# A change to a kernel

A Trainium2 kernel in raw Bass. Each change is traced through the code before it is run; then its result is given, and at the end why.

## The reference

~~~python
import numpy as np
import jax
import jax.numpy as jnp
def _softmax(x, axis=-1):
    return jax.nn.softmax(x, axis=axis)
def _gelu(x):
    return jax.nn.gelu(x, approximate=True)
def _silu(x):
    return jax.nn.silu(x)
def _sigmoid(x):
    return jax.nn.sigmoid(x)
def _layernorm(x, axis=-1, eps=1e-05):
    m = jnp.mean(x, axis=axis, keepdims=True)
    v = jnp.var(x, axis=axis, keepdims=True)
    return (x - m) / jnp.sqrt(v + eps)
def _scatter_add(tgt, idx, src, axis=0):
    return tgt.at[idx].add(src)
def _segment_sum(src, seg, n):
    return jax.ops.segment_sum(src, seg, n)
kernel_name = 'mk_adaln_ffn_d1_seqx_r4_7113fd'
def setup_inputs(seed: int=0):
    np.random.seed(seed)
    _w = jnp.asarray
    def _rec_inputs():
        import jax
        import jax.numpy as jnp
        _rk = jax.random.key(seed)
        x = -0.000125 + 0.9999 * jax.random.normal(jax.random.fold_in(_rk, 1), (128, 64, 256), jnp.float32)
        _lenS = 64 - jax.random.randint(jax.random.fold_in(_rk, 7), (128,), 0, max(1, 64 // 4) + 1, jnp.int32)
        _lenS2 = 64 - jax.random.randint(jax.random.fold_in(_rk, 8), (128,), 0, max(1, 64 // 4) + 1, jnp.int32)
        cond_1024 = -0.00493535 + 1.00056 * jax.random.normal(jax.random.fold_in(_rk, 11), (128, 256), jnp.float32)
        return (x, cond_1024)
    x, cond_1024 = _rec_inputs()
    def _L0_cond_setup():
        import jax, jax.numpy as jnp
        import numpy as np
        import math
        N, T, D, H = (64, 128, 256, 256)
        key = jax.random.key(seed)
        k1, k2, k3, k4 = jax.random.split(key, 4)
        x = jax.random.normal(k1, (N, T, D), dtype=jnp.float32)
        h0 = jax.random.normal(k2, (N, H), dtype=jnp.float32)
        Wx = jax.random.normal(k3, (D, H), dtype=jnp.float32) / math.sqrt(D)
        Wh = jax.random.normal(k4, (H, H), dtype=jnp.float32) / math.sqrt(H)
        b = jnp.zeros((H,), dtype=jnp.float32)
        return {'x': x, 'h0': h0, 'Wx': Wx, 'Wh': Wh, 'b': b}
    _L0_cond_all = _L0_cond_setup()
    _L0_cond_in = {k: v for k, v in _L0_cond_all.items() if k in ('Wx', 'Wh', 'b')}
    del _L0_cond_all
    def _L0_ffn_setup():
        import jax, jax.numpy as jnp
        import numpy as np
        B, S, D, E = (2, 512, 256, 8)
        key = jax.random.key(seed)
        ks = jax.random.split(key, 5)
        x = jax.random.normal(ks[0], (B, S, D), dtype=jnp.float32)
        router_w = jax.random.normal(ks[1], (E, D), dtype=jnp.float32) * 0.02
        router_b = jnp.zeros((E,), dtype=jnp.float32)
        expert_w = jax.random.normal(ks[2], (E, D, D), dtype=jnp.float32) * 0.02
        expert_b = jnp.zeros((E, D), dtype=jnp.float32)
        return {'x': x, 'router_w': router_w, 'router_b': router_b, 'expert_w': expert_w, 'expert_b': expert_b}
    _L0_ffn_all = _L0_ffn_setup()
    _L0_ffn_in = {k: v for k, v in _L0_ffn_all.items() if k in ('router_w', 'router_b', 'expert_w', 'expert_b')}
    del _L0_ffn_all
    return {'x': x, 'cond_1024': cond_1024, 'L0_cond_Wx': _L0_cond_in['Wx'], 'L0_cond_Wh': _L0_cond_in['Wh'], 'L0_cond_b': _L0_cond_in['b'], 'L0_ffn_router_w': _L0_ffn_in['router_w'], 'L0_ffn_router_b': _L0_ffn_in['router_b'], 'L0_ffn_expert_w': _L0_ffn_in['expert_w'], 'L0_ffn_expert_b': _L0_ffn_in['expert_b']}
def reference(x, cond_1024, L0_cond_Wx, L0_cond_Wh, L0_cond_b, L0_ffn_router_w, L0_ffn_router_b, L0_ffn_expert_w, L0_ffn_expert_b):
    import jax
    import jax.numpy as jnp
    def _L0_cond_ref(x, h0, Wx, Wh, b):
        import jax, jax.numpy as jnp
        import numpy as np
        import math
        N, T, D, H = (64, 128, 256, 256)
        xW = jnp.einsum('ntd,dh->nth', x, Wx) + b
        def step(prev_h, xw_t):
            next_h = jnp.tanh(prev_h @ Wh + xw_t)
            return (next_h, next_h)
        _, hs = jax.lax.scan(step, h0, jnp.swapaxes(xW, 0, 1))
        return jnp.swapaxes(hs, 0, 1)
    def _L0_ffn_ref(x, router_w, router_b, expert_w, expert_b):
        import jax, jax.numpy as jnp
        import numpy as np
        B, S, D, E = (2, 512, 256, 8)
        logits = jnp.einsum('bsd,ed->bse', x, router_w) + router_b
        probs = jax.nn.softmax(logits, axis=-1)
        weights = jnp.max(probs, axis=-1)
        top1 = jnp.argmax(probs, axis=-1)
        y_all = jnp.einsum('bsd,eod->bseo', x, expert_w) + expert_b
        y = jnp.take_along_axis(y_all, top1[:, :, None, None], axis=2)[:, :, 0, :]
        out = y * weights[:, :, None]
        return out
    x = x + _L0_ffn_ref(_L0_cond_ref(x, cond_1024, L0_cond_Wx, L0_cond_Wh, L0_cond_b), L0_ffn_router_w, L0_ffn_router_b, L0_ffn_expert_w, L0_ffn_expert_b)
    return x
_drawn_inputs = setup_inputs
def setup_inputs(seed=0):
    import zlib
    import numpy as np
    out = dict(_drawn_inputs(seed))
    spreads = {'L0_cond_b': (0.0, 0.426),
     'L0_ffn_router_b': (0.0, 0.286),
     'L0_ffn_expert_b': (0.0, 0.457)}
    factors = {'cond_1024': 7.126}
    for name, (base, spread) in spreads.items():
        noise = np.random.default_rng([zlib.crc32(name.encode()), seed]).standard_normal(out[name].shape)
        drawn = base * np.exp(spread * noise) if base else spread * noise
        out[name] = jnp.asarray(drawn.astype(out[name].dtype))
    for name, factor in factors.items():
        out[name] = (out[name] * factor).astype(out[name].dtype)
    return out
~~~

## The kernel

This version passes the check below. Parts that the changes do not touch are left out, as marked.

~~~python
from contextlib import ExitStack
import concourse.bass as bass
from concourse import mybir
F32 = mybir.dt.float32
F32R = mybir.dt.float32r
BF16 = mybir.dt.bfloat16
U32 = mybir.dt.uint32
ALU = mybir.AluOpType
ACT = mybir.ActivationFunctionType
AX = mybir.AxisListType
P = 128
T = 64
D = 256
KC = D // P
E = 8
NTOK = P * T
GS = 4
NG = T // GS
GW = GS * P
NB = 4
NI = NG // NB
CAP = NTOK + P
ROWS = E * CAP
LW = P + E
COL_L, COL_H1, COL_X = P, LW, LW + P
COL_W, COL_ID = COL_X + D, COL_X + D + 1
RW = 2 * D + 16
NT = NTOK // P + E
ROUND = 8388608.0
RB = 8
RP = 4
def later(i):
    return not (isinstance(i, int) and i == 0)
def adaln_moe_kernel(nc, xT, x, cT, Wx, Wh, b, rwT, rb, weT, be, out):
    ctx = ExitStack()
    with ctx:
        def sb(name, shape, dt=F32):
            return ctx.enter_context(nc.sbuf_tensor(name, shape, dt))
        def ps(name, shape, dt=F32):
            return ctx.enter_context(nc.psum_tensor(name, shape, dt))
        def sem(name):
            return ctx.enter_context(nc.semaphore(name))
        srt = nc.dram_tensor("sorted_rows", [ROWS, RW], F32).ap()
        out_rows = out.rearrange("n t d -> (n t) d")
        wx = sb("wx", [P, KC, D])
        wx_hi = sb("wx_hi", [P, KC, D], F32R)
        wx_lo = sb("wx_lo", [P, KC, D], F32R)
        wh = sb("wh", [P, KC, D])
        bias = sb("bias", [P, KC])
        idr = sb("idr", [P, 2 * LW])
        rb_bc = sb("rb_bc", [P, GS, E])
        we = sb("we", [P, KC, E * D])
        we_hi = [sb(f"we_hi{k}", [P, E * D], F32R) for k in range(KC)]
        we_lo = [sb(f"we_lo{k}", [P, E * D], F32R) for k in range(KC)]
        be2 = sb("be2", [2, E * D])
        be_hi = sb("be_hi", [2, E * D], F32R)
        be_t = sb("be_t", [2, E * D])
        be_parts = sb("be_parts", [2, E * D], F32R)
        ones2 = sb("ones2", [2, P], F32R)
        tri = sb("tri", [P, P], BF16)
        ones = sb("ones", [P, P], BF16)
# ... lines 62 to 67 stand in the diff
        x_first = sb("x_first", [P, KC, GW])
        xg = [sb(f"xg{i}", [P, KC, GW]) for i in range(2)]
        x_hi = [sb(f"x_hi{i}", [P, KC, GW], F32R) for i in range(2)]
        x_lo = [sb(f"x_lo{i}", [P, KC, GW], F32R) for i in range(2)]
        h0 = sb("h0", [P, KC, P])
        hT = [sb(f"hT{i}", [P, KC, P]) for i in range(GS)]
        rows = [sb(f"rows{i}", [P, GS, RW]) for i in range(NB)]
        lg = sb("lg", [P, GS, E])
        mx = sb("mx", [P, GS])
        dl = sb("dl", [P, GS, E])
# ... lines 78 to 82 left out
        oh = sb("oh", [P, GS, E], BF16)
        oh_sum = sb("oh_sum", [P, E])
        cum = sb("cum", [P, E], BF16)
        region = sb("region", [P, GS])
        rs = sb("rs", [P, GS, E])
        slot = [sb(f"slot{i}", [P, GS], U32) for i in range(NB)]
        filler = sb("filler", [P, RW])
        frac = sb("frac", [P, E])
        scan = [sb(f"scan{i}", [P, E // 2 + E]) for i in range(4)]
        cex = sb("cex", [P, E])
# ... lines 93 to 98 stand in the diff
        tile_cols = sb("tile_cols", [P, 2])
        tab = sb("tab", [2, NT], U32)
        tile_in = [sb(f"tile_in{i}", [P, RW]) for i in range(RB)]
        tile_id = [sb(f"tile_id{i}", [P, 1], U32) for i in range(RB)]
        tile_out = [sb(f"tile_out{i}", [P, D]) for i in range(RB)]
        hs_hi = [sb(f"hs_hi{i}", [P, KC, P], F32R) for i in range(RP)]
        hs_lo = [sb(f"hs_lo{i}", [P, KC, P], F32R) for i in range(RP)]
        pre = [[ps(f"pre{i}{j}", [P, GW]) for j in range(KC)] for i in range(2)]
        ptr = [ps(f"ptr{i}", [P, 512]) for i in range(2)]
# ... lines 108 to 117 stand in the diff
        wx_in = sem("wx_in")
        wh_in = sem("wh_in")
        b_in = sem("b_in")
        r_in = sem("r_in")
        be_in = sem("be_in")
        x_first_in = sem("x_first_in")
        x_rest_in = sem("x_rest_in")
        we_in = sem("we_in")
        xg_in = [sem(f"xg_in{i}") for i in range(2)]
        xn_in = [sem(f"xn_in{i}") for i in range(NB)]
# ... lines 128 to 132 left out
        w_ready = sem("w_ready")
        split_ready = sem("split_ready")
        wx_done = sem("wx_done")
        pre_ready = sem("pre_ready")
        h_ready = sem("h_ready")
        tr_ready = sem("tr_ready")
        hn_ready = sem("hn_ready")
        d_ready = sem("d_ready")
        e_ready = sem("e_ready")
        oh_ready = sem("oh_ready")
        rank_ready = sem("rank_ready")
        slots_ready = sem("slots_ready")
        scat = [sem(f"scat{i}") for i in range(NB)]
# ... lines 146 to 151 stand in the diff
        h_chain = sem("h_chain")
        tabc_ready = sem("tabc_ready")
        tabp_ready = sem("tabp_ready")
        tab_ready = sem("tab_ready")
        t_in = [sem(f"t_in{i}") for i in range(RB)]
        t_tr = [sem(f"t_tr{i}") for i in range(RP)]
        t_hi = [sem(f"t_hi{i}") for i in range(RP)]
        t_lo = [sem(f"t_lo{i}") for i in range(RP)]
        t_y = [sem(f"t_y{i}") for i in range(RP)]
        t_o = [sem(f"t_o{i}") for i in range(RB)]
        t_out = [sem(f"t_out{i}") for i in range(RB)]
        def routed(i, bs, half):
            g = NB * i + bs
            return (g, 0, GS) if half is None else (g + half, half * GS // 2, GS // 2)
        block = ctx.enter_context(nc.Block())
        def column(eng, n, i, most):
            return nc.values_load_multi_w_load_instructions(
                tab[n:n + 1, bass.ds(i * RB, RB)], engines=[eng.engine], min_val=0, max_val=most,
                skip_runtime_bounds_check_because="the table holds nothing else")[1]
        @block.sync
        def _(sp):
            def load_group(i, bs):
                if later(i) or bs > 2:
                    sp.wait_ge(split_ready, NB * i + bs - 2)
                sp.dma_start(xg[bs % 2][:, :, :].rearrange("p k n -> p (k n)"),
                             xT[NB * i + bs, :, :]).then_inc(xg_in[bs % 2], 16)
            def load_rows(i, bs):
                if later(i):
                    sp.wait_ge(scat[bs], i * (16 * GS))
                sp.dma_start(rows[bs][:, :, COL_X:COL_X + D],
                             x[:, bass.ds((NB * i + bs) * GS, GS), :]).then_inc(xn_in[bs], 16)
            first = xT[0, :, :].rearrange("p (k n) -> p k n", k=KC)
            sp.dma_start(x_first[:, :, 0:P], first[:, :, 0:P]).then_inc(x_first_in, 16)
            sp.dma_start(h0[:, :, :].rearrange("p k n -> p (k n)"), cT).then_inc(wh_in, 16)
            sp.dma_start(x_first[:, :, P:GW], first[:, :, P:GW]).then_inc(x_rest_in, 16)
            load_group(0, 1)
            load_rows(0, 0)
            def body(i):
                for bs in range(0 if later(i) else 2, NB):
                    load_group(i, bs)
                    load_rows(*((i, bs - 1) if bs else (i - 1, NB - 1)))
                    if not later(i):
                        sp.wait_ge(consts, 1)
                        for e in range((bs - 2) * E // 2, (bs - 1) * E // 2):
                            sp.dma_start(srt[e * CAP:e * CAP + P, :], filler[:, :]).then_inc(filled, 16)
            body(0)
            with sp.Fori(1, NI) as i:
                body(i)
            load_rows(NI - 1, NB - 1)
# ... lines 201 to 207 stand in the diff
                    if later(i):
# ... lines 209 to 214 stand in the diff
        def _(pool):
            pool.memset(warm[:, 0:1], 0.0).then_inc(warm_ready, 1)
            pool.memset(idr[:, 0:P], 0.0).then_inc(g_chain, 1)
            pool.memset(idr[:, 2 * LW - P:2 * LW], 0.0).then_inc(g_chain, 1)
            pool.memset(tri[:, :], 1.0).then_inc(g_chain, 1)
            pool.memset(filler[:, :], 0.0).then_inc(g_chain, 1)
            pool.memset(ones[:, :], 1.0)
            pool.memset(ones2[:, :].bitcast(F32), 1.0)
            pool.memset(cum[:, :], 1.0)
            for bs in range(NB):
                pool.memset(rows[bs][:, :, COL_ID + 1:RW], 0.0)
            pool.iota(e_m8[:, :, :], pattern=[[0, GS], [1, E]], base=-E, channel_multiplier=0,
                      allow_small_or_imprecise_dtypes=True)
            pool.iota(pid[:, :], pattern=[[0, 1]], base=0, channel_multiplier=1,
                      allow_small_or_imprecise_dtypes=True)
# ... lines 230 to 235 stand in the diff
            pool.iota(ids[:, :], pattern=[[1, T]], base=0, channel_multiplier=T)
            pool.wait_ge(g_chain, 4)
            pool.iota(filler[:, COL_ID:COL_ID + 1].bitcast(U32), pattern=[[0, 1]], base=NTOK, channel_multiplier=0)
            for at in (0, 2 * LW - P):
                pool.affine_select(out=idr[:, at:at + P], in_=idr[:, at:at + P], compare_op=ALU.not_equal, fill=1.0,
                                   base=0, pattern=[[-1, P]], channel_multiplier=1)
            pool.affine_select(out=tri[:, :], in_=tri[:, :], compare_op=ALU.is_gt, fill=0.0,
                               base=0, pattern=[[1, P]], channel_multiplier=-1).then_inc(consts, 1)
            def scatter(i, bs, half=None):
                r, s0, n = routed(i, bs, half)
                pool.wait_ge(slots_ready, r + 1)
                pool.wait_ge(hn_ready, (NB * i + bs) * GS + s0 + n)
                pool.wait_ge(xn_in[bs], i * 16 + 16)
                pool.sem_inc(pool_go, 1)
                for s in range(s0, s0 + n):
                    pool.indirect_dma_start(
                        out=srt[:, :], out_offset=bass.IndirectOffsetOnAxis(ap=slot[bs][:, s:s + 1], axis=0),
                        in_=rows[bs][:, s, :], in_offset=None).then_inc(scat[bs], 16)
            with pool.Fori(0, NI - 1) as i:
                for bs in range(NB):
                    scatter(i, bs)
            for bs in range(NB - 1):
                scatter(NI - 1, bs)
            for half in range(2):
                scatter(NI - 1, NB - 1, half)
            last_token = pool.to_reg(NTOK - 1)
            with pool.Fori(0, NT // RB) as i:
                for q in range(RB):
                    pool.wait_ge(t_o[q], i + 1)
                    pool.sem_inc(pool_go, 1)
                    pool.indirect_dma_start(
                        out=out_rows, out_offset=bass.IndirectOffsetOnAxis(ap=tile_id[q][:, 0:1], axis=0),
                        in_=tile_out[q][:, :], in_offset=None,
                        bounds_check=last_token, oob_is_err=False).then_inc(t_out[q], 16)
            for q in range(RB):
                pool.wait_ge(t_out[q], 16 * (NT // RB))
        @block.scalar
        def _(act):
# ... lines 274 to 278 left out
            act.dma_start(idr[:, P:P + KC * E], rwT).then_inc(r_in, 16)
            act.dma_start(rb_bc[:, :, :], bass.AP(tensor=rb.tensor, offset=rb.offset,
                                                  ap=[[0, P], [0, GS], [1, E]])).then_inc(r_in, 16)
            act.dma_start(be2[:, :], bass.AP(tensor=be.tensor, offset=be.offset,
                                             ap=[[0, 2], [1, E * D]])).then_inc(be_in, 16)
# ... lines 284 to 291 left out
            def store_h(i, bs, s):
                t = NB * GS * i + GS * bs + s
                if s == 0 and later(i):
                    act.wait_ge(scat[bs], i * (16 * GS))
                act.wait_ge(tr_ready, t + 1)
                nc.scalar.copy(rows[bs][:, s, 0:COL_X], ptr[s % 2][:, 0:COL_X]).then_inc(hn_ready, 1)
            def exps(i, bs, half=None):
                r, s0, n = routed(i, bs, half)
                act.wait_ge(d_ready, r + 1)
                nc.scalar.activation(ex[:, s0:s0 + n, :], dl[:, s0:s0 + n, :], ACT.Exp).then_inc(e_ready, 1)
            def body(i):
                for bs in range(NB):
                    last = (i, bs - 1) if bs else (i - 1, NB - 1)
                    for s in range(GS):
# ... lines 306 to 308 left out
                        elif bs or later(i):
                            store_h(*last, GS - 1)
                        if s == 1 and (bs or later(i)):
                            exps(*last)
            body(0)
            with act.Fori(1, NI) as i:
                body(i)
            exps(NI - 1, NB - 1, 0)
            store_h(NI - 1, NB - 1, GS - 1)
            exps(NI - 1, NB - 1, 1)
            def tiles(i):
                for q in range(RB):
                    qp, n = q % RP, RB // RP * i + q // RP
                    act.wait_ge(t_tr[qp], n + 1)
                    if q >= RP or later(i):
                        act.wait_ge(t_y[qp], n)
                    nc.scalar.copy(hs_hi[qp][:, :, :].rearrange("p k n -> p (k n)"), pt2[qp][:, 0:D]).then_inc(t_hi[qp], 1)
            tiles(0)
            with act.Fori(1, NT // RB) as i:
                tiles(i)
# ... lines 329 to 331 left out
        def _(dve):
            V = nc.vector
            dve.wait_ge(wx_in, 16)
            V.tensor_copy(wx_hi[:, :, :], wx[:, :, :]).then_inc(w_ready, 1)
            dve.wait_ge(w_ready, 1)
            V.tensor_tensor(wx_lo[:, :, :], wx[:, :, :], wx_hi[:, :, :].bitcast(F32), ALU.subtract).then_inc(w_ready, 1)
            def split(i, bs):
# ... lines 339 to 341 left out
                if later(i) or bs > 2:
# ... lines 343 to 345 left out
                V.tensor_tensor(x_lo[ring][:, :, :], xg[ring][:, :, :], x_hi[ring][:, :, :].bitcast(F32),
                                ALU.subtract).then_inc(split_ready, 1)
            def route_choose(i, bs, half=None):
                r, s0, n = routed(i, bs, half)
                c = RK * r
                at = slice(s0, s0 + n)
                def over_e(a):
                    return a[:, at].rearrange("p (s o) -> p s o", o=1).to_broadcast([P, n, E])
                dve.wait_ge(hn_ready, (NB * i + bs) * GS + s0 + n)
                V.tensor_tensor(lg[:, at, :], rows[bs][:, at, COL_L:COL_L + E], rb_bc[:, at, :], ALU.add).then_inc(v_chain, 1)
                dve.wait_ge(v_chain, c + 1)
                V.reduce_max(mx[:, at], lg[:, at, :], AX.X).then_inc(v_chain, 1)
                dve.wait_ge(v_chain, c + 2)
                V.tensor_tensor(dl[:, at, :], lg[:, at, :], over_e(mx), ALU.subtract).then_inc(d_ready, 1)
                dve.wait_ge(d_ready, r + 1)
                V.scalar_tensor_tensor(out=ea[:, at, :], in0=dl[:, at, :], scalar=0.0, in1=e_m8[:, at, :],
                                       op0=ALU.is_ge, op1=ALU.mult).then_inc(v_chain, 1)
                dve.wait_ge(v_chain, c + 3)
                V.tensor_reduce(ei[:, at], ea[:, at, :], AX.X, ALU.min).then_inc(v_chain, 1)
                dve.wait_ge(v_chain, c + 4)
                V.tensor_tensor(oh[:, at, :], e_m8[:, at, :], over_e(ei), ALU.is_equal).then_inc(oh_ready, 1)
                if half != 1:
                    dve.wait_ge(oh_ready, r + 1)
                    V.tensor_reduce(oh_sum[:, :], oh[:, at, :].rearrange("p s e -> p e s"), AX.X,
                                    ALU.add).then_inc(sum_ready, 1)
            def route_place(i, bs, half=None):
                r, s0, n = routed(i, bs, half)
                c = RK * r + CHOOSE
                at = slice(s0, s0 + n)
                V.tensor_scalar(region[:, at], ei[:, at], float(CAP), float(E * CAP), ALU.mult, ALU.add)
                dve.wait_ge(rank_ready, r + 1)
                V.tensor_tensor(rs[:, at, :], p_rank[:, at, :], oh[:, at, :], ALU.mult).then_inc(v_chain, 1)
                if half != 1:
                    dve.wait_ge(sum_ready, r + 1)
                    if later(i) or bs:
                        dve.wait_ge(cum_ready, r)
                    V.tensor_tensor(cum[:, :], cum[:, :], oh_sum[:, :], ALU.add).then_inc(cum_ready, 1)
                dve.wait_ge(v_chain, c + 1)
                V.reduce_sum(sf[:, at], rs[:, at, :], AX.X)
                dve.wait_ge(e_ready, r + 1)
                V.reduce_sum(sm[:, at], ex[:, at, :], AX.X).then_inc(v_chain, 1)
                dve.wait_ge(v_chain, c + 2)
                if later(i) and not half:
                    dve.wait_ge(scat[bs], i * (16 * GS))
                V.tensor_tensor(slot[bs][:, at], region[:, at], sf[:, at], ALU.add)
                V.reciprocal(rows[bs][:, at, COL_W], sm[:, at])
                V.tensor_copy(rows[bs][:, at, COL_ID].bitcast(U32),
# ... lines 393 to 402 stand in the diff
                        split(i + 1, bs + 2 - NB)
                    if not later(i):
                        split_bias() if bs == 0 else split_experts(bs - 1)
                    elif last and bs == 0:
                        split_experts(NB - 1)
            def split_bias():
                dve.wait_ge(be_in, 16)
                V.tensor_copy(be_hi[:, :], be2[:, :])
                V.tensor_scalar(be_t[:, :], be2[:, :], pid[0:2, 0:1], None, ALU.mult).then_inc(w_ready, 1)
                dve.wait_ge(w_ready, 3)
                V.scalar_tensor_tensor(out=be_parts[:, :], in0=be_hi[:, :].bitcast(F32), scalar=sgn[:, 0:1],
                                       in1=be_t[:, :], op0=ALU.mult, op1=ALU.add).then_inc(w_ready, 1)
            def split_experts(n):
                k, at = divmod(n * (KC * E * D // NB), E * D)
                cols = slice(at, at + KC * E * D // NB)
                if n == 0:
                    dve.wait_ge(we_in, 16)
                V.tensor_copy(we_hi[k][:, cols], we[:, k, cols]).then_inc(we_ready, 1)
# ... lines 421 to 426 stand in the diff
            body(0)
            with dve.Fori(1, NI - 1) as i:
                body(i)
            body(NI - 1, last=True)
# ... lines 431 to 462 stand in the diff
                    dve.wait_ge(t_y[qp], n)
                dve.wait_ge(t_hi[qp], n + 1)
# ... lines 465 to 487 stand in the diff
            def project_first(s):
                cols = slice(s * P, (s + 1) * P)
                for j in range(KC):
                    for k in range(KC):
                        mm(acc(0, 0, s, j), wx[:, k, j * P:(j + 1) * P], x_first[:, k, cols],
                           start=(k == 0), stop=False, skip_group_check=True)
            def project(ring, s):
                j, k = s // KC, s % KC
                cols = slice(j * P, (j + 1) * P)
                mm(pre[ring][j][:, :], wx_hi[:, k, cols], x_hi[ring][:, k, :], start=(k == 0), stop=False, skip_group_check=True)
                mm(pre[ring][j][:, :], wx_lo[:, k, cols], x_hi[ring][:, k, :], start=False, stop=False, skip_group_check=True)
                last = mm(pre[ring][j][:, :], wx_hi[:, k, cols], x_lo[ring][:, k, :], start=False, stop=False, skip_group_check=True)
                if s == GS - 1:
                    last.then_inc(wx_done, 1)
            def recur(i, bs, s, first=False):
                t = NB * GS * i + GS * bs + s
                old = h0 if first else hT[(s - 1) % GS]
                for j in range(KC):
                    for k in range(KC):
                        if j == 0 and not first:
                            pe.wait_ge(h_ready, KC * t - 1 + k)
                        last = mm(acc(i, bs, s, j), wh[:, k, j * P:(j + 1) * P], old[:, k, :],
                                  start=False, stop=(k == KC - 1), skip_group_check=True)
                    last.then_inc(pre_ready, 1)
            def after(i, bs, s):
                t = NB * GS * i + GS * bs + s
                if later(i) or bs or s > 1:
                    pe.wait_ge(hn_ready, t - 1)
                for k in range(KC):
# ... lines 517 to 526 stand in the diff
                       oh[:, s, :].rearrange("p (o e) -> p o e", o=1).to_broadcast([P, end - 1 - s, E]),
                       start=False, stop=False, skip_group_check=True)
                if later(i) or bs:
                    pe.wait_ge(cum_ready, r)
                mm(p_rank[:, s0:end, :], ones[:, :], cum[:, :].rearrange("p (o e) -> p o e", o=1).to_broadcast([P, n, E]),
                   start=False, stop=True, skip_group_check=True).then_inc(rank_ready, 1)
            def body(i, last=False):
                for bs in range(NB):
                    before = (i, bs - 1) if bs else (i - 1, NB - 1)
                    started = bs > 0 or later(i)
                    for s in range(GS):
                        recur(i, bs, s, first=not started and s == 0)
                        late = last and bs == NB - 1
                        if late and s == 2:
                            rank(*before)
# ... lines 542 to 544 left out
                            project_first(s + 1)
                        if s:
                            if not started and s == 1:
                                pe.wait_ge(consts, 1)
                                pe.wait_ge(r_in, 32)
                            after(i, bs, s - 1)
                        elif started:
                            after(*before, GS - 1)
                        if not (last and bs == NB - 1):
                            if s == 0:
# ... lines 555 to 561 stand in the diff
            pe.wait_ge(wh_in, 32)
            body(0)
            with pe.Fori(1, NI - 1) as i:
                body(i)
            body(NI - 1, last=True)
# ... lines 567 to 582 stand in the diff
                if q >= RP or later(i):
                    pe.wait_ge(t_lo[qp], n)
                for k in range(KC):
                    last = nc.tensor.transpose(pt2[qp][:, k * P:(k + 1) * P], tile_in[q][:, k * LW:k * LW + P], idr[:, 0:P])
                last.then_inc(t_tr[qp], 1)
            def product(i, q, at):
                qp, n = q % RP, RB // RP * i + q // RP
                cols = bass.ds(at, D)
                if q >= RP:
                    pe.wait_ge(t_o[q - RP], i + 1)
                elif later(i):
                    pe.wait_ge(t_o[q + RP], i)
                mm(py[qp][:, 0:D], ones2[:, :], be_parts[:, cols], start=True, stop=False, skip_group_check=True)
                pe.wait_ge(t_hi[qp], n + 1)
                for k in range(KC):
                    mm(py[qp][:, 0:D], hs_hi[qp][:, k, :], we_hi[k][:, cols], start=False, stop=False, skip_group_check=True)
                    mm(py[qp][:, 0:D], hs_hi[qp][:, k, :], we_lo[k][:, cols], start=False, stop=False, skip_group_check=True)
                pe.wait_ge(t_lo[qp], n + 1)
                for k in range(KC):
# ... lines 602 to 617 stand in the diff
    import concourse.bacc as bacc
    from concourse.bass_utils import run_bass_kernel_spmd
    def chunks(a):
        a = np.asarray(a)
        return np.ascontiguousarray(a.reshape(KC, P, -1).transpose(1, 0, 2).reshape(P, -1))
    x = np.ascontiguousarray(x)
    xT = np.ascontiguousarray(x.reshape(P, NG, GS, KC, P).transpose(1, 4, 3, 2, 0).reshape(NG, P, KC * GW))
    arrays = {
        "xT": xT,
        "x": x,
        "cT": chunks(np.asarray(cond_1024).T),
        "Wx": chunks(L0_cond_Wx),
        "Wh": chunks(L0_cond_Wh),
        "b": chunks(np.asarray(L0_cond_b).reshape(D, 1)),
        "rwT": chunks(np.asarray(L0_ffn_router_w).T),
        "rb": np.ascontiguousarray(L0_ffn_router_b).reshape(1, E),
        "weT": chunks(np.asarray(L0_ffn_expert_w).transpose(2, 0, 1).reshape(D, E * D)),
        "be": np.ascontiguousarray(L0_ffn_expert_b).reshape(1, E * D),
# ... lines 636 to 638 left out
    out = nc.dram_tensor("out", (P, T, D), F32, kind="ExternalOutput").ap()
# ... lines 640 to 642 left out
~~~

## The check

Each version is built for the chip and then run in the instruction-level simulator with its race detector on. The run must end, and the outputs must be finite and agree with the reference within bounds. A version can fail by a data race, a semaphore race, a deadlock, NaN or inf, wrong values, a read of memory that it has not written, or a refusal by the build. The simulator fills memory that was never written with NaN and refuses most reads of bytes that still belong to an earlier tile. The race detector takes semaphore waits and drains, with what follows from them, as order. Queue order serves between TensorE's matmuls and transposes, except in the row-tile case below; on another engine it does not order a compute instruction's write after an earlier compute instruction's read, whatever the distance. It also counts as data races, when nothing orders them, two engines on one PSUM bank and 32-partition quadrant, reads included; two matmuls from different row tiles of one tiling mode into one bank and quadrant; and two Pool instructions in which different Q7 cores both read or both write the same 16 partitions, the cores being counted from each operand's start partition. A wait on an engine's compute instruction covers its earlier compute instructions. Most reads of SBUF or PSUM bytes last written under another tensor's name are refused, padding included.

## Change 1, to the kernel above

~~~diff
--- before.py
+++ after.py
@@ -62,6 +62,8 @@
         e_m8 = sb("e_m8", [P, GS, E])
         pid = sb("pid", [P, 1])
         tile_back = sb("tile_back", [P, E])
+        tile_on = sb("tile_on", [P, E])
+        first_row = sb("first_row", [P, E])
         warm = sb("warm", [P, 2])
         sgn = sb("sgn", [2, 1])
         ids = sb("ids", [P, T], U32)
@@ -93,6 +95,15 @@
         inl = sb("inl", [P, E])
         inr = sb("inr", [P, E])
         back = sb("back", [P, E])
+        done = sb("done", [P, E])
+        done_half = sb("done_half", [P, E])
+        cin8 = sb("cin8", [P, E])
+        todo_row = sb("todo_row", [P, E])
+        gap = sb("gap", [P, E])
+        prod2 = sb("prod2", [P, E])
+        over = sb("over", [P, 1])
+        over_at = sb("over_at", [NT, NT], BF16)
+        skip = sb("skip", [P, NT - RB], U32)
         at_row = sb("at_row", [P, E])
         prod = sb("prod", [P, E])
         inl_sum = sb("inl_sum", [P, 1])
@@ -108,10 +119,12 @@
         pcn = ps("pcn", [P, 512])
         prk = ps("prk", [P, 512])
         p_rank = prk[:, 0:GS * E].rearrange("p (s e) -> p s e", s=GS)
-        p_cnt = pcn[:, 64:64 + E]
-        p_tab = pcn[0:2, 128:128 + NT]
-        py = [pre[0][0], pre[0][1], pre[1][0], pre[1][1]]
-        pt2 = [ptr[0], ptr[1], pcn, prk]
+        p_early = prk[:, 64:64 + E]
+        p_cnt = prk[:, 72:72 + E]
+        p_tab = prk[0:2, 128:128 + NT]
+        p_over = prk[:, 256:256 + NT - RB]
+        pt2 = [pre[1][0], pre[1][1], ptr[0], ptr[1]]
+        py = [pre[0][0], pre[0][1], pcn, prk]
         def acc(i, bs, s, j):
             bank = (pcn, prk)[j] if bs == 0 and s % 2 and not later(i) else pre[bs % 2][j]
             return bank[:, s * P:(s + 1) * P]
@@ -146,6 +159,9 @@
         sum_ready = sem("sum_ready")
         cum_ready = sem("cum_ready")
         cnt_ready = sem("cnt_ready")
+        over_ready = sem("over_ready")
+        overp_ready = sem("overp_ready")
+        skip_ready = sem("skip_ready")
         filled = sem("filled")
         we_ready = sem("we_ready")
         hi_ready = sem("hi_ready")
@@ -201,7 +217,7 @@
             sp.wait_ge(filled, 16 * E)
             sp.wait_ge(tab_ready, 1)
             for bs in range(NB):
-                sp.wait_ge(scat[bs], NI * 16 * GS)
+                sp.wait_ge(scat[bs], (NI - 1) * 16 * GS)
             def tiles(i):
                 starts = column(sp, 0, i, ROWS - P)
                 for q in range(RB):
@@ -209,6 +225,9 @@
                         sp.wait_ge(t_o[q], i)
                     sp.dma_start(tile_in[q][:, :], srt[bass.ds(starts[q], P), :]).then_inc(t_in[q], 16)
             tiles(0)
+            sp.wait_ge(tab_ready, 2)
+            for bs in range(NB):
+                sp.wait_ge(scat[bs], NI * 16 * GS)
             with sp.Fori(1, NT // RB) as i:
                 tiles(i)
         @block.gpsimd
@@ -230,6 +249,10 @@
             pool.iota(sgn[:, :], pattern=[[0, 1]], base=1, channel_multiplier=-2,
                       allow_small_or_imprecise_dtypes=True)
             pool.iota(tile_back[:, :], pattern=[[CAP, E]], base=-P, channel_multiplier=-P,
+                      allow_small_or_imprecise_dtypes=True)
+            pool.iota(first_row[:, :], pattern=[[CAP, E]], base=P, channel_multiplier=0,
+                      allow_small_or_imprecise_dtypes=True)
+            pool.iota(tile_on[:, :], pattern=[[CAP, E]], base=P, channel_multiplier=P,
                       allow_small_or_imprecise_dtypes=True)
             for a in scan:
                 pool.memset(a[:, 0:E // 2], 0.0)
@@ -393,10 +416,15 @@
                               ids[:, bass.ds((NB * i + bs) * GS + s0, n)]).then_inc(slots_ready, 1)
             def body(i, last=False):
                 for bs in range(NB):
+                    if last and bs == 2:
+                        dve.wait_ge(tabp_ready, 1)
+                        V.tensor_copy(tab[:, 0:RB], p_tab[:, 0:RB]).then_inc(tab_ready, 1)
                     if bs or later(i):
                         before = (i, bs - 1) if bs else (i - 1, NB - 1)
                         route_choose(*before)
                         route_place(*before)
+                    if last and bs == 1:
+                        early_table()
                     if bs < NB - 2:
                         split(i, bs + 2)
                     elif not last:
@@ -421,6 +449,57 @@
                 dve.wait_ge(we_ready, 2 * n + 1)
                 V.tensor_tensor(we_lo[k][:, cols], we[:, k, cols], we_hi[k][:, cols].bitcast(F32),
                                 ALU.subtract).then_inc(we_ready, 1)
+            chain = [0]
+            def link(ins):
+                chain[0] += 1
+                ins.then_inc(h_chain, 1)
+                dve.wait_ge(h_chain, chain[0])
+            H = E // 2
+            whole = [a[:, H:H + E] for a in scan]
+            cin = whole[3]
+            def owners():
+                link(V.tensor_scalar(whole[0], frac[:, :], ROUND, ROUND, ALU.add, ALU.subtract))
+                for n in range(3):
+                    link(V.tensor_tensor(whole[n + 1], whole[n], scan[n][:, H - (1 << n):H - (1 << n) + E], ALU.add))
+                V.tensor_scalar(inl[:, :], cin, pid[:, 0:1], None, ALU.is_le)
+                link(V.tensor_tensor(cex[:, :], cin, whole[0], ALU.subtract))
+                V.scalar_tensor_tensor(out=inr[:, :], in0=cex[:, :], scalar=pid[:, 0:1], in1=inl[:, :],
+                                       op0=ALU.is_le, op1=ALU.subtract)
+                V.reduce_sum(inl_sum[:, :], inl[:, :], AX.X)
+            def columns():
+                V.tensor_scalar(tile_cols[:, 1:2], inl_sum[:, :], float(E - 1), float(D), ALU.min, ALU.mult)
+                link(V.tensor_tensor(prod[:, :], at_row[:, :], inr[:, :], ALU.mult))
+                V.reduce_sum(tile_cols[:, 0:1], prod[:, :], AX.X).then_inc(tabc_ready, 1)
+            def early_table():
+                dve.wait_ge(cnt_ready, 1)
+                link(V.tensor_scalar(frac[:, :], p_early, 1.0 / P, (3 * P - 1) / (2.0 * P), ALU.mult, ALU.subtract))
+                owners()
+                link(V.scalar_tensor_tensor(out=at_row[:, :], in0=cex[:, :], scalar=float(-P), in1=tile_on[:, :],
+                                            op0=ALU.mult, op1=ALU.add))
+                columns()
+                link(V.tensor_scalar(cin8[:, :], cin, float(RB), None, ALU.min))
+                link(V.scalar_tensor_tensor(out=done[:, :], in0=cex[:, :], scalar=float(RB), in1=cin8[:, :],
+                                            op0=ALU.min, op1=ALU.subtract))
+                link(V.tensor_scalar(done_half[:, :], done[:, :], -1.0, (P + 1) / (2.0 * P), ALU.mult, ALU.add))
+                link(V.scalar_tensor_tensor(out=todo_row[:, :], in0=done[:, :], scalar=float(-P), in1=first_row[:, :],
+                                            op0=ALU.mult, op1=ALU.add))
+            def late_table():
+                dve.wait_ge(cnt_ready, 2)
+                V.tensor_tensor(back[:, :], p_cnt, tile_back[:, :], ALU.add)
+                link(V.scalar_tensor_tensor(out=frac[:, :], in0=p_cnt, scalar=1.0 / P, in1=done_half[:, :],
+                                            op0=ALU.mult, op1=ALU.subtract))
+                owners()
+                link(V.scalar_tensor_tensor(out=at_row[:, :], in0=cex[:, :], scalar=float(P), in1=back[:, :],
+                                            op0=ALU.mult, op1=ALU.add))
+                columns()
+                link(V.tensor_tensor(gap[:, :], todo_row[:, :], at_row[:, :], ALU.subtract))
+                link(V.tensor_tensor(prod2[:, :], gap[:, :], inr[:, :], ALU.mult))
+                link(V.reduce_sum(over[:, :], prod2[:, :], AX.X))
+                V.tensor_scalar(over_at[:, :], idr[0:NT, 0:NT], over[0:NT, 0:1], None, ALU.mult).then_inc(over_ready, 1)
+                dve.wait_ge(tabp_ready, 2)
+                V.tensor_copy(tab[:, RB:NT], p_tab[:, RB:NT]).then_inc(tab_ready, 1)
+                dve.wait_ge(overp_ready, 1)
+                V.tensor_scalar(skip[:, :], p_over, pid[:, 0:1], float(NTOK), ALU.is_gt, ALU.mult).then_inc(skip_ready, 1)
             split(0, 1)
             dve.wait_ge(consts, 1)
             dve.wait_ge(r_in, 32)
@@ -431,32 +510,6 @@
             for half in range(2):
                 route_choose(NI - 1, NB - 1, half)
                 route_place(NI - 1, NB - 1, half)
-            chain = [0]
-            def link(ins):
-                chain[0] += 1
-                ins.then_inc(h_chain, 1)
-                dve.wait_ge(h_chain, chain[0])
-            H = E // 2
-            whole = [a[:, H:H + E] for a in scan]
-            dve.wait_ge(cnt_ready, 1)
-            V.tensor_tensor(back[:, :], p_cnt, tile_back[:, :], ALU.add)
-            link(V.tensor_scalar(frac[:, :], p_cnt, 1.0 / P, (P + 1) / (2.0 * P), ALU.mult, ALU.subtract))
-            link(V.tensor_scalar(whole[0], frac[:, :], ROUND, ROUND, ALU.add, ALU.subtract))
-            for n in range(3):
-                link(V.tensor_tensor(whole[n + 1], whole[n], scan[n][:, H - (1 << n):H - (1 << n) + E], ALU.add))
-            cin = whole[3]
-            V.tensor_scalar(inl[:, :], cin, pid[:, 0:1], None, ALU.is_le)
-            link(V.tensor_tensor(cex[:, :], cin, whole[0], ALU.subtract))
-            V.scalar_tensor_tensor(out=inr[:, :], in0=cex[:, :], scalar=pid[:, 0:1], in1=inl[:, :],
-                                   op0=ALU.is_le, op1=ALU.subtract)
-            V.reduce_sum(inl_sum[:, :], inl[:, :], AX.X)
-            link(V.scalar_tensor_tensor(out=at_row[:, :], in0=cex[:, :], scalar=float(P), in1=back[:, :],
-                                        op0=ALU.mult, op1=ALU.add))
-            V.tensor_scalar(tile_cols[:, 1:2], inl_sum[:, :], float(E - 1), float(D), ALU.min, ALU.mult)
-            link(V.tensor_tensor(prod[:, :], at_row[:, :], inr[:, :], ALU.mult))
-            V.reduce_sum(tile_cols[:, 0:1], prod[:, :], AX.X).then_inc(tabc_ready, 1)
-            dve.wait_ge(tabp_ready, 1)
-            V.tensor_copy(tab[:, :], p_tab).then_inc(tab_ready, 1)
             def low_parts(i, q):
                 qp, n = q % RP, RB // RP * i + q // RP
                 if q >= RP or later(i):
@@ -465,23 +518,34 @@
                 V.tensor_tensor(hs_lo[qp][:, :, :].rearrange("p k n -> p (k n)"), pt2[qp][:, 0:D],
                                 hs_hi[qp][:, :, :].rearrange("p k n -> p (k n)").bitcast(F32),
                                 ALU.subtract).then_inc(t_lo[qp], 1)
-            def tiles(i):
+            def finish(i, q):
+                qp, n = q % RP, RB // RP * i + q // RP
+                if later(i):
+                    dve.wait_ge(t_out[q], i * 16)
+                dve.wait_ge(t_y[qp], n + 1)
+                ids_in = tile_in[q][:, COL_ID:COL_ID + 1].bitcast(U32)
+                if later(i):
+                    V.tensor_tensor(tile_id[q][:, :], ids_in, skip[:, bass.ds((i - 1) * RB + q, 1)], ALU.max)
+                else:
+                    V.tensor_copy(tile_id[q][:, :], ids_in)
+                V.scalar_tensor_tensor(out=tile_out[q][:, :], in0=py[qp][:, 0:D],
+                                       scalar=tile_in[q][:, COL_W:COL_W + 1],
+                                       in1=tile_in[q][:, COL_X:COL_X + D],
+                                       op0=ALU.mult, op1=ALU.add).then_inc(t_o[q], 1)
+            low_ahead = RP
+            for q in range(low_ahead):
+                low_parts(0, q)
+            late_table()
+            for q in range(RB):
+                finish(0, q)
+                if q + low_ahead < RB:
+                    low_parts(0, q + low_ahead)
+            with dve.Fori(1, NT // RB) as i:
                 low_parts(i, 0)
                 for q in range(RB):
                     if q + 1 < RB:
                         low_parts(i, q + 1)
-                    qp, n = q % RP, RB // RP * i + q // RP
-                    if later(i):
-                        dve.wait_ge(t_out[q], i * 16)
-                    dve.wait_ge(t_y[qp], n + 1)
-                    V.tensor_copy(tile_id[q][:, :], tile_in[q][:, COL_ID:COL_ID + 1].bitcast(U32))
-                    V.scalar_tensor_tensor(out=tile_out[q][:, :], in0=py[qp][:, 0:D],
-                                           scalar=tile_in[q][:, COL_W:COL_W + 1],
-                                           in1=tile_in[q][:, COL_X:COL_X + D],
-                                           op0=ALU.mult, op1=ALU.add).then_inc(t_o[q], 1)
-            tiles(0)
-            with dve.Fori(1, NT // RB) as i:
-                tiles(i)
+                    finish(i, q)
         @block.tensor
         def _(pe):
             mm = nc.tensor.matmul
@@ -517,10 +581,18 @@
                     last = mm(ptr[s % 2][:, k * P:k * P + LW], hT[s][:, k, :], idr[:, k * LW:(k + 1) * LW],
                               start=(k == 0), stop=(k == KC - 1), skip_group_check=True)
                 last.then_inc(tr_ready, 1)
-            def rank(i, bs, half=None):
+            def rank(i, bs, half=None, counts=None):
                 r, s0, n = routed(i, bs, half)
                 end = s0 + n
                 pe.wait_ge(oh_ready, r + 1)
+                if counts == "early":
+                    pe.wait_ge(cum_ready, r)
+                    mm(p_early, ones[:, :], cum[:, :], start=True, stop=True, skip_group_check=True).then_inc(cnt_ready, 1)
+                elif counts == "all":
+                    for s in range(s0, end):
+                        mm(p_cnt, ones[:, :], oh[:, s, :], start=(s == s0), stop=False, skip_group_check=True)
+                    pe.wait_ge(cum_ready, r)
+                    mm(p_cnt, ones[:, :], cum[:, :], start=False, stop=True, skip_group_check=True).then_inc(cnt_ready, 1)
                 mm(p_rank[:, s0:end, :], tri[:, :], oh[:, s0:end, :], start=True, stop=False, skip_group_check=True)
                 for s in range(s0, end - 1):
                     mm(p_rank[:, s + 1:end, :], ones[:, :],
@@ -555,7 +627,11 @@
                                 pe.wait_ge(split_ready, NB * i + bs + 1)
                             project(1 - bs % 2, s)
                         if s == 1 and started and not late:
-                            rank(*before)
+                            rank(*before, counts="early" if last and bs == 1 else None)
+                        if last and bs == 2 and s == 0:
+                            pe.wait_ge(tabc_ready, 1)
+                            mm(p_tab[:, 0:RB], tile_cols[:, :], idr[:, 0:RB], start=True, stop=True,
+                               skip_group_check=True).then_inc(tabp_ready, 1)
             pe.wait_ge(wx_in, 16)
             pe.wait_ge(x_first_in, 16)
             project_first(0)
@@ -567,16 +643,6 @@
             pe.wait_ge(h_ready, KC * T)
             after(NI - 1, NB - 1, GS - 1)
             rank(NI - 1, NB - 1, 0)
-            rank(NI - 1, NB - 1, 1)
-            for s in range(GS // 2, GS):
-                mm(p_cnt, ones[:, :], oh[:, s, :], start=(s == GS // 2), stop=False, skip_group_check=True)
-            mm(p_cnt, ones[:, :], cum[:, :], start=False, stop=True, skip_group_check=True).then_inc(cnt_ready, 1)
-            pe.wait_ge(tabc_ready, 1)
-            mm(p_tab, tile_cols[:, :], idr[:, 0:NT], start=True, stop=True, skip_group_check=True).then_inc(tabp_ready, 1)
-            pe.wait_ge(w_ready, 4)
-            pe.wait_ge(we_ready, 2 * NB)
-            pe.wait_ge(tab_ready, 1)
-            pe.wait_ge(hn_ready, T)
             def turn(i, q):
                 qp, n = q % RP, RB // RP * i + q // RP
                 pe.wait_ge(t_in[q], i * 16 + 16)
@@ -602,16 +668,39 @@
                     last = mm(py[qp][:, 0:D], hs_lo[qp][:, k, :], we_hi[k][:, cols], start=False, stop=(k == KC - 1),
                               skip_group_check=True)
                 last.then_inc(t_y[qp], 1)
-            def tiles(i):
+            pe.wait_ge(tab_ready, 1)
+            matrix_at = column(pe, 1, 0, (E - 1) * D)
+            turn(0, 0)
+            turn(0, 1)
+            rank(NI - 1, NB - 1, 1, counts="all")
+            pe.wait_ge(hn_ready, T)
+            turn(0, 2)
+            turn(0, 3)
+            pe.wait_ge(w_ready, 4)
+            pe.wait_ge(we_ready, 2 * NB)
+            for q in range(RP - 1):
+                product(0, q, matrix_at[q])
+            pe.wait_ge(tabc_ready, 2)
+            mm(p_tab[:, RB:NT], tile_cols[:, :], idr[:, 0:NT - RB], start=True, stop=True,
+               skip_group_check=True).then_inc(tabp_ready, 1)
+            pe.wait_ge(over_ready, 1)
+            mm(p_over, ones[0:NT, :], over_at[:, 0:NT - RB], start=True, stop=True,
+               skip_group_check=True).then_inc(overp_ready, 1)
+            pe.wait_ge(skip_ready, 1)
+            product(0, RP - 1, matrix_at[RP - 1])
+            turn(0, RP)
+            for q in range(RP, RB):
+                if q + 1 < RB:
+                    turn(0, q + 1)
+                product(0, q, matrix_at[q])
+            pe.wait_ge(tab_ready, 2)
+            with pe.Fori(1, NT // RB) as i:
                 matrix_at = column(pe, 1, i, (E - 1) * D)
                 turn(i, 0)
                 for q in range(RB):
                     if q + 1 < RB:
                         turn(i, q + 1)
                     product(i, q, matrix_at[q])
-            tiles(0)
-            with pe.Fori(1, NT // RB) as i:
-                tiles(i)
 def kernel(x, cond_1024, L0_cond_Wx, L0_cond_Wh, L0_cond_b, L0_ffn_router_w, L0_ffn_router_b, L0_ffn_expert_w,
            L0_ffn_expert_b):
     import numpy as np
~~~

### Trace

1. The diff, in order.
- SBUF: adds `tile_on`, `first_row`, `done`, `done_half`, `cin8`, `todo_row`, `gap`, `prod2`, `over`, `over_at` (bf16) and `skip` (U32), under 1 KiB per partition.
- PSUM: `p_early` (columns 64:72), `p_cnt` (72:80), `p_tab` (128:200) and `p_over` (256:320) all lie in `prk`; `pt2` and `py` are reassigned, with `py[3]` = `prk`.
- Semaphores: `over_ready`, `overp_ready`, `skip_ready`.
- Sync: first tiles wait `tab_ready` 1 and `scat` 192; later ones `tab_ready` 2 and `scat` 256.
- Pool: two iotas.
- Vector: `early_table`, `late_table`, `finish`, and a skip column per later tile.
- Tensor: `rank(counts=...)`, an early `p_tab` matmul, and a new tail order.

2. Numbers: NT = 72, NI = 4, NB = 4, RB = 8, NT-RB = 64. `cum` starts at 1, so `ones` times `cum` gives count + 128. At `last and bs == 1` the call is `rank(3, 0)`, r = 12, with `pe.wait_ge(cum_ready, 12)`: groups 0 to 11, 6144 tokens. Could Vector rewrite `cum` during that read? Its add for r = 12 stands after `dve.wait_ge(rank_ready, r + 1)`, which comes from a later TensorE matmul. Closed.

3. `p_early` is followed at once by `p_rank` matmuls in the same bank. Could `early_table` read during them? It runs after `route_place(3, 0)`, whose wait on `rank_ready` 13 covers them. Could `p_early` be written while Vector reads `p_rank` for r = 11? `pe.wait_ge(oh_ready, 13)` is met by `route_choose(3, 0)`, after that read. Their `start=True` clears bits and not data, as the Trainium skill says of PSUM, so the finished `p_early` survives. Closed.

4. Early `p_tab[:, 0:RB]`: TensorE waits `tabc_ready` 1, raised by `columns()` after the `p_early` reads. Vector waits `tabp_ready` 1 and copies at bs = 2, before `route_choose(3, 1)`; the next `prk` write, `rank(3, 1)`, waits `oh_ready` 14, raised after that copy. No cycle: `early_table` needs only `cnt_ready` 1, which was already issued. `split(3, 3)` follows it and gives `split_ready` 15, which TensorE needs at bs = 2 and gets.

5. Early arithmetic: frac = (cnt+128)/128 - 383/256 = cnt/128 - 0.496, rounded to floor(cnt/128). For cnt of 31 or less frac is below -0.25, and under 2^23 the fp32 spacing is 0.5, so 8388608 + frac becomes 8388607.5 and the result is -0.5. That would shift the `at_row` of following experts by 64 rows. It matters only when such an expert lies before the eighth full tile, which depends on the drawn biases. Possible wrong values, not certain.

6. Late arithmetic: `done` is minus the tiles taken, `done_half` is taken + 0.5039, and frac is cnt/128 + 0.496 - taken, giving ceil - taken. The sum is at most 71 - 8 = 63, within 64. `gap` is 0 to 127 where it overlaps tiles already done, exact in bf16; elsewhere it is negative or falls on filler rows. Skipped ids become `max(id, 8192)`, out of bounds and dropped. The `skip` index (i-1)*8+q runs 0 to 63. Closed.

7. Sync waits `scat[bs]` at 192 while scatters of i = 3 may follow. Can i = 3 increments fill that count? `route_place(3, bs)` waits `scat[bs]` 192 before it writes the slots, and the Pool scatter waits `slots_ready`. So they come only after 192. The early tiles hold full tiles of groups 0 to 11, apart from step 5's case, hence rows disjoint from those of i = 3. Closed.

8. Tail banks. `pt2[0:2]` = `pre[1]`: `pe.wait_ge(h_ready, KC * T)` closes the tanh reads. `ptr` is written by `turn(0, 2)` after `hn_ready` 64. `pcn` was last used in group 0. The `p_cnt` matmuls follow `oh_ready` 17, raised after the half 0 `p_rank` read. Vector reads `p_cnt` after `rank_ready` 17 and `cnt_ready` 2. All ordered.

9. The late table in `prk`. TensorE:
`pe.wait_ge(tabc_ready, 2)`; `mm(p_tab[:, RB:NT], ...)` raising `tabp_ready` to 2; `pe.wait_ge(over_ready, 1)`; `mm(p_over, ...)` raising `overp_ready`.
Vector:
`V.tensor_scalar(over_at...)` raising `over_ready` to 1; `dve.wait_ge(tabp_ready, 2)`; `V.tensor_copy(tab[:, RB:NT], p_tab[:, RB:NT])` raising `tab_ready` to 2; `dve.wait_ge(overp_ready, 1)`; the `skip` instruction.
Is the `p_over` matmul ordered against the copy? `over_ready` is raised by the instruction before the copy, so meeting it says nothing of the copy. TensorE's `tab_ready` 2 wait stands far below, before the loop. The copy waits only on `tabp_ready` 2, the matmul before `p_over`. In the other direction `overp_ready` is awaited only after the copy. So neither orders the other.

10. Do they share a bank and quadrant? `prk` is [128, 512] fp32, 2 KiB per partition, one bank. `p_tab` is partitions 0:2, quadrant 0. `p_over` has `ones[0:NT, :]` as its stationary operand, 128 output columns, so it writes partitions 0:128, quadrant 0 included. Bytes differ (columns 136:200 against 256:320), but the Trainium skill's PSUM page says TensorE writing and VectorE reading one bank and quadrant at once collide even at disjoint columns. They are also likely to overlap in time: four Vector operations separate `tabc_ready` 2 from the end of `over_at`, by when the `p_tab` matmul is probably finished and both sides are released together.

11. Remaining places. `product(0, 3)` writes `prk` after `skip_ready` 1, covering all Vector reads. `tile_cols` is rewritten after `tabp_ready` 1. `scan`, `frac` and `inl` are rewritten behind `link` waits. No tail cycle: low parts 0 to 3 need turns 0 to 3 only, products 0 to 2 need those low parts, `late_table` needs TensorE up to `p_over`, and `finish(0, 3)` needs `product(0, 3)`, released by `skip_ready`.

12. Weighing: the unordered pair of step 9, TensorE writing `p_over` and Vector copying `p_tab` in `prk` quadrant 0, exists on every schedule and is met before any output comparison. The rounding of step 5 depends on data and would show later. The forecast is a PSUM bank conflict reported as a data race.

Verdict before the run: it fails with a data race (chance of passing: 5 in 100).

### Result

The version produced NaN or inf.

~~~text
NonfiniteError: sorted_rows has 67584 nan elements, 100%
~~~

## Trying a fix

Step 5 found the rounding. The message's 67584 is 128 times RW = 528, one whole `tile_in` load from `sorted_rows`. Two successive experts with at most 31 early tokens, after one with n tiles, likely make `inr` -1 at p = n - 1: the start lands 128n + 64 rows into a nearly empty region. With this `ROUND`, `frac` must not fall below -0.25. Step 9's collision needs its own wait.

~~~diff
--- before.py
+++ after.py
@@ -474,4 +474,5 @@
                 dve.wait_ge(cnt_ready, 1)
                 link(V.tensor_scalar(frac[:, :], p_early, 1.0 / P, (3 * P - 1) / (2.0 * P), ALU.mult, ALU.subtract))
+                link(V.tensor_scalar(frac[:, :], frac[:, :], 0.0, None, ALU.max))
                 owners()
                 link(V.scalar_tensor_tensor(out=at_row[:, :], in0=cex[:, :], scalar=float(-P), in1=tile_on[:, :],
@@ -685,4 +686,5 @@
                skip_group_check=True).then_inc(tabp_ready, 1)
             pe.wait_ge(over_ready, 1)
+            pe.wait_ge(tab_ready, 2)
             mm(p_over, ones[0:NT, :], over_at[:, 0:NT - RB], start=True, stop=True,
                skip_group_check=True).then_inc(overp_ready, 1)
~~~

Clamped at 0, `frac` rounds to 0 for every count below 64 and is unchanged above, so every early tile is a full, written one. The `tab_ready` 2 wait puts the `p_over` matmul after the copy of `p_tab`. It cannot deadlock, since the copy needs only `tabp_ready` 2, raised just before. The extra link moves no fixed count. What remains is a race on `sorted_rows` between early loads and the last scatters, should it be judged by more than the rows touched. Chance of passing: 82 in 100.

The patched version passed the check.

The pass bears out that the NaN is gone and that no race, deadlock or wrong value is left in the simulator; the patched version was not run on a chip. The patch cures: the clamp keeps `frac` non-negative, and the wait gives up only the overlap of the `p_over` matmul with the copy of `p_tab`. Neither hunk was run alone, so the second is not proven needed. The feared race on `sorted_rows` was not reported.

## Why change 1 failed

The code decides the case. `ROUND` is 2^23, and below it fp32 spacing is 0.5, so the add and subtract are sure to give a whole number only for an argument that does not fall below -0.25. Before the change frac was cnt/128 + 0.496, never negative; the early floor removed that.

A chip is harmed: the Trainium skill gives VectorE fp32 compute, so `tab` is equally wrong and stale HBM rows are processed. On chip, not run.

The trace in hindsight. Step 5 found the fractional rounding but stopped at "shift the `at_row` of following experts by 64 rows" and "Possible wrong values". It ran one small expert only. Its limit, an expert "before the eighth full tile", is also too narrow: two small experts right after the eighth full tile have `cex` 8 and 7.5 and `cin` 7.5 and 7, which makes `inr` -1 at p = 7. Two -0.5 terms carried through `cin`, `cex`, `inr` and the `prod` sum would have shown a tile with three nonzero `inr` terms, 1, -1 and 1, and so a start row that belongs to neither owner. It also overlooked that rows beyond an expert's count are unwritten, hence NaN.

Step 6 closed `done`, `gap` and the total of 63 as if taken tiles were whole; a small expert can give `done` = +0.5, so that closure is false.

Step 12 ranked badly: the load of early tiles needs only `tab_ready` 1 and the `scat` and `filled` counts, whereas `p_over` comes after three products, so the NaN is met first. The missing order of step 9 follows from the printed waits, and the same-bank rule is a skill page's, but no run reported that race. The patched version does not have it: `pe.wait_ge(tab_ready, 2)` now stands before `p_over`, ordering the copy first.

To carry over. When a table's rounding changes from ceiling to floor under a 2^23 magic constant, check whether its argument can go negative, and carry the resulting -0.5 through the running sums with two small entries, not one.
